# A change to a kernel

A Trainium2 kernel in raw Bass. Each change is traced through the code before it is run; then its result is given, and at the end why.

## The inputs

From the reference program:

~~~python
kernel_name = 'mk_vit_tower_d2_tok_img768_r4_dcd939'
~~~

The reference program's inputs, by name, type and shape:

~~~text
x: float32 [8, 3, 128, 128]
L0_tok_W: float32 [192, 768]
L0_tok_b: float32 [192]
L0_attn_w_inp: float32 [1, 192, 576]
L0_attn_b_inp: float32 [576]
L0_attn_w_out: float32 [1, 192, 192]
L0_attn_b_out: float32 [192]
L0_attn_omega: float32 [16, 16]
L0_ffn_Wg: float32 [192, 4]
L0_ffn_bg: float32 [4]
L0_ffn_Wge: float32 [4, 192, 8]
L0_ffn_bge: float32 [4, 8]
L0_ffn_W1: float32 [32, 192, 768]
L0_ffn_b1: float32 [32, 768]
L0_ffn_W2: float32 [32, 768, 192]
L0_ffn_b2: float32 [32, 192]
L1_attn_Wq: float32 [192, 192]
L1_attn_bq: float32 [192]
L1_attn_Wk: float32 [192, 192]
L1_attn_bk: float32 [192]
L1_attn_Wv: float32 [192, 192]
L1_attn_bv: float32 [192]
L1_attn_Wo: float32 [192, 192]
L1_attn_bo: float32 [192]
L1_ffn_gate_weight: float32 [8, 192]
L1_ffn_gate_bias: float32 [8]
L1_ffn_w1: float32 [8, 128, 192]
L1_ffn_w2: float32 [8, 192, 128]
L1_ffn_w3: float32 [8, 128, 192]
L1_ffn_sw1: float32 [128, 192]
L1_ffn_sw2: float32 [192, 128]
L1_ffn_sw3: float32 [128, 192]
~~~

## The kernel

This version passes the check below. Parts that the changes do not touch are left out, as marked.

~~~python
import math
from contextlib import ExitStack, nullcontext
import numpy as np
import concourse.bass as bass
from concourse import mybir
F32 = mybir.dt.float32
I32 = mybir.dt.int32
U32 = mybir.dt.uint32
F16 = mybir.dt.float16
BF16 = mybir.dt.bfloat16
ALU = mybir.AluOpType
ACT = mybir.ActivationFunctionType
X = mybir.AxisListType.X
P = 128
NIMG, NCH, IMG, PATCH = 8, 3, 128, 16
SIDE = IMG // PATCH
SEQ = SIDE * SIDE
TOK = NIMG * SEQ
NT = TOK // P
IPT = P // SEQ
D = 192
DA, DB = P, D - P
PD = NCH * PATCH * PATCH
KP = PD // P
H, HD = 12, 16
HPAD = 32
HG = P // HPAD
HB = H // HG
NPAIR = H // 2
VW = HD + 1
LN_EPS = 1e-5
RFM_EPS = 1e-6
G, EG = 4, 8
NE = G * EG
# ... lines 35 to 47 stand in the diff
N1 = E1 + 1
BIG = 1.0e30
BANK = 512
# ... lines 51 to 57 stand in the diff
NCONST = _at
def shape_constants():
    c = np.zeros((P, NCONST), np.float32)
    def put(name, a):
        c[:, CONST[name][0]:CONST[name][1]] = a
    row = np.arange(P)
    pos = row % SEQ
    put("ident", np.eye(P))
    put("causal", np.arange(SEQ)[None, :] >= pos[:, None])
    put("future", -BIG * (np.arange(SEQ)[None, :] > pos[:, None]))
    half = D // 2
    freq = (1.0 / (np.float32(10000.0) ** (np.arange(half, dtype=np.float32) * np.float32(2.0) / np.float32(D)))).astype(np.float32)
    ang = pos.astype(np.float32)[:, None] * freq[None, :]
    put("rope_cos", turn_pairs_apart(np.repeat(np.cos(ang), 2, axis=1)))
# ... lines 72 to 85 stand in the diff
def columns(w, twice=False, bias=None):
    out = np.zeros((P, 2, w.shape[1]), np.float32)
    out[:, 0], out[0:DB, 1] = w[0:DA], w[DA:D]
    if twice:
        out[DB:P, 1] = w[DA:D]
    if bias is not None:
# ... lines 92 to 99 left out
def laid_out(i):
# ... lines 101 to 115 left out
    b1T = np.zeros((P, KH, NE + OVPAD), np.float32)
# ... lines 117 to 121 left out
    w1 = i["L0_ffn_W1"]
    w1_tail = w1[:, DA:D].reshape(NE, DB, 2, HID // 2).transpose(0, 2, 1, 3).reshape(NE, P, HID // 2)
    w2 = i["L0_ffn_W2"].reshape(NE, KH, P, D).transpose(0, 2, 1, 3).reshape(NE, P, KH * D)
    a["experts"] = np.ascontiguousarray(np.concatenate([w1[:, 0:DA], w1_tail, w2], axis=2))
    w1, w3, w2 = (np.concatenate([i["L1_ffn_s" + n][None], i["L1_ffn_" + n]]) for n in ("w1", "w3", "w2"))
# ... lines 127 to 130 left out
def vit_tower(nc, dram, consts, out, dbg=None):
    es = ExitStack()
    with es:
        def sb(name, shape, dt=F32):
            return es.enter_context(nc.sbuf_tensor(name, shape, dt))
        def sem(name):
            return es.enter_context(nc.semaphore(name))
        xn_rows = nc.dram_tensor("xn_rows", (TOK, XW), F32).ap()
        y_picks = nc.dram_tensor("y_picks", (PICKS * TOK, D), F32).ap()
        cst = sb("cst", [P, NCONST])
# ... lines 141 to 147 stand in the diff
        wtokT = sb("wtokT", [P, KP, D])
        def views(tile, *shapes):
            out, at = [], 0
            for shape in shapes:
                n = math.prod(shape)
                v = tile[:, at:at + n]
                out.append(v.rearrange("p (a b) -> p a b", a=shape[0]) if len(shape) == 2 else v)
                at += n
# ... lines 156 to 162 stand in the diff
        wqkT0, wv0, wo0 = views(attn0_w, (3, D + 1), (2, D), (2, D))
        wqkv1, wo1, bo1 = views(attn1_in, (2, 3 * D), (2, D), (D,))
        wroute, broute, b1T, gate_wT, gate_b = views(route_in, (2, G + NE), (G + NE,), (KH, NE + OVPAD), (2, E1), (E1,))
        b1_rows, b2_rows = expert_rows[:, 0:HID], expert_rows[:, HID:HID + D]
        wo, bo = [wo0, wo1], [bo0, bo1]
# ... lines 168 to 183 left out
        probs = sb("probs", [P, NT, H, SEQ])
# ... lines 185 to 201 left out
        group_gate = sb("group_gate", [P, 2, NT, G])
        comb = sb("comb", [P, NT, NE])
        combT = sb("combT", [NE, TOK])
        extra = sb("extra", [P, 1 + NE])
        extra_sum = sb("extra_sum", [P, 1 + NE])
# ... lines 207 to 232 stand in the diff
        chosen_1 = [pick_e[:, r, 0, :].rearrange("p (t e) -> p t e", t=NT) for r in range(2)]
        score_sum, cw = sb("score_sum", [P, NT]), sb("cw", [P, NT, E1])
        rope_swap = after_probs.rearrange("p (t n) -> p t n", t=NT)
        silu = after_probs[:, 0:2 * TOK].rearrange("p (b n) -> p b n", b=2)
        gated = after_probs[:, 2 * TOK:4 * TOK].rearrange("p (b n) -> p b n", b=2)
        ps = es.enter_context(nc.psum_tensor("ps", [P, 8, BANK], F32))
        x_in_dma = [sem(f"x_in_dma{t}") for t in range(NT)]
        wtok_dma, const_dma, attn0_rows_dma, attn0_dma, attn1_dma = sem("wtok_dma"), sem("const_dma"), sem("attn0_rows_dma"), sem("attn0_dma"), sem("attn1_dma")
        pads_zeroed, rows_zeroed = sem("pads_zeroed"), sem("rows_zeroed")
        embed_mm = sem("embed_mm")
        filler_ready = sem("filler_ready")
        h_ready, hb_ready = sem("h_ready"), sem("hb_ready")
        moments, deviation = sem("moments"), sem("deviation")
        sqrt_loaded = sem("sqrt_loaded")
        xn_ready, xnT_mm, xnT_sb = sem("xn_ready"), sem("xnT_mm"), sem("xnT_sb")
        omega_step, omega_sb = sem("omega_step"), sem("omega_sb")
        w_feat_mm, w_feat_sb = sem("w_feat_mm"), sem("w_feat_sb")
        v_mm, v_sb = sem("v_mm"), sem("v_sb")
        qk_mm, feat_centred, qk_pad_ready = sem("qk_mm"), sem("feat_centred"), sem("qk_pad_ready")
        rope_sum = sem("rope_sum")
        qk_padT_mm, qk_padT_sb = sem("qk_padT_mm"), sem("qk_padT_sb")
        scores_mm, scores_read, centred, probs_exp = sem("scores_mm"), sem("scores_read"), sem("centred"), sem("probs_exp")
        probsT_mm, probsT_sb = sem("probsT_mm"), sem("probsT_sb")
        att_mm, att_ready, attT_mm, attT_sb, proj_mm = sem("att_mm"), sem("att_ready"), sem("attT_mm"), sem("attT_sb"), sem("proj_mm")
        route_dma, xn_dma = sem("route_dma"), sem("xn_dma")
        logits_mm, chosen_ready, counts_mm, count_col_mm = sem("logits_mm"), sem("chosen_ready"), sem("counts_mm"), sem("count_col_mm")
        tables_ready, onehot_ready, ids_mm, ids_sb = sem("tables_ready"), sem("onehot_ready"), sem("ids_mm"), sem("ids_sb")
        pool_may = sem("pool_may")
        gates_centred, gates_exp, comb_ready = sem("gates_centred"), sem("gates_exp"), sem("comb_ready")
        extra_col_ready, extra_at_mm, ov_onehot_ready, ov_mm, tile_info_ready = (
            sem("extra_col_ready"), sem("extra_at_mm"), sem("ov_onehot_ready"), sem("ov_mm"), sem("tile_info_ready"))
# ... lines 264 to 272 stand in the diff
        gate_mm, score_ready = sem("gate_mm"), sem("score_ready")
        up1_mm, silu_done, gated_ready, down1_mm, summed = sem("up1_mm"), sem("silu_done"), sem("gated_ready"), sem("down1_mm"), sem("summed")
# ... lines 275 to 298 stand in the diff
                    with engine.If(tiles > r * STEPS):
                        body(r + ROUNDS, r, False, tiles)
                    engine.nop()
            return tiles
        block = es.enter_context(nc.Block())
        @block.sync
        def _(sp):
            for t in range(NT):
                sp.dma_start(patchesT[:, t].rearrange("p k n -> p (k n)"), dram["patches"][:, t * KP * P:(t + 1) * KP * P]).then_inc(x_in_dma[t], 16)
            sp.dma_start(attn0_rows[:, :], dram["attn0_rows"]).then_inc(attn0_rows_dma, 16)
# ... lines 309 to 336 stand in the diff
        @block.gpsimd
        def _(pool):
            pool.memset(qk_pad[:, :, :, HD:HPAD], 0.0).then_inc(pads_zeroed, 1)
            pool.memset(v_bd[:, :, :, :], 0.0).then_inc(pads_zeroed, 1)
            pool.memset(att[:, :, D:XW], 0.0).then_inc(pads_zeroed, 1)
# ... lines 342 to 349 left out
            pool.tensor_copy(place16[:, :], const("place")).then_inc(tables_ready, 1)
            pool.tensor_copy(ident16[:, :], ident).then_inc(mask_ready, 1)
            pool.tensor_copy(future16[:, :, :], const("future").unsqueeze(1).to_broadcast([P, HB, SEQ])).then_inc(mask_ready, 1)
            pool.tensor_copy(row_codes[:, :, :, 0], const("token").unsqueeze(2).to_broadcast([P, NT, NE])).then_inc(tables_ready, 1)
            pool.wait_ge(attn0_rows_dma, 16)
            for a in range(2):
                if a == 1:
                    pool.wait_ge(attn1_dma, 16)
# ... lines 358 to 360 left out
                for t in range(NT):
                    pool.wait_ge(h_ready, h_round * NT + t + 1)
                    pool.tensor_tensor(hb[:, t], h[:, t], bo[a][:, :], ALU.add).then_inc(hb_ready, 1)
                if a == 0:
                    def gather(i, u, first=False):
                        tile, x_u = i * STEPS + u, u % RING
                        pool.wait_ge(ids_sb, tile + 1)
                        if not (first and u < RING):
                            pool.wait_ge(rowsT_mm, tile - RING + 1)
                        pool.sem_inc(pool_may, 1)
                        pool.indirect_dma_start(out=x_rows[:, x_u, :], out_offset=None, in_=xn_rows,
                                                in_offset=bass.IndirectOffsetOnAxis(ap=row_ids[:, u % STEPS, 0:1], axis=0),
                                                bounds_check=TOK - 1, oob_is_err=False).then_inc(x_dma[x_u], 16)
                    def send(i, ov_round, first, tiles):
                        for u in range(STEPS):
                            with where_tile(pool, tiles, ov_round, u):
                                with where_tile(pool, tiles, ov_round, u + IDS_AHEAD):
                                    gather(i, u + IDS_AHEAD)
                                pool.wait_ge(y_ready, i * STEPS + u + 1)
# ... lines 380 to 395 left out
        def _(act):
# ... lines 397 to 422 left out
            def features_turned(t):
                act.wait_ge(qk_padT_mm, t + 1)
                bank = TURN_BANK[0][t]
                act.activation(qk_padT[:, t].rearrange("p (b j) n -> p b (j n)", b=2), ps[:, bank:bank + 2, 0:HB * P], ACT.Identity,
                               bias=const("rfm_eps")).then_inc(qk_padT_sb, 1)
            def values_out(a, halves):
                act.wait_ge(v_mm, 2 * (a + 1))
                for g in halves:
                    for q in range(2):
                        rows = slice(q * SEQ, (q + 1) * SEQ)
# ... lines 433 to 445 left out
            def attention_1():
                for t in range(NT):
                    act.wait_ge(qk_mm, NT + t + 1)
                    act.copy(turned[:, t], ps[:, t, 0:2 * D]).then_inc(qk_sb, 1)
                for t in range(NT):
                    act.wait_ge(qk_padT_mm, NT + t + 1)
                    bank = TURN_BANK[1][t]
                    act.copy(qk_padT[:, t].rearrange("p (b j) n -> p b (j n)", b=2), ps[:, bank:bank + 2, 0:HB * P]).then_inc(qk_padT_sb, 1)
                def exponents(t):
                    act.wait_ge(centred, t + 1)
                    act.activation(probs[:, t].rearrange("p h k -> p (h k)"), probs[:, t].rearrange("p h k -> p (h k)"),
                                   ACT.Exp, scale=float(HD) ** -0.5).then_inc(probs_exp, 1)
                def probs_turned(t):
                    act.wait_ge(probsT_mm, t + 1)
                    bank = OUT_BANK[t]
                    act.copy(probsT[:, t].rearrange("p (b j) n -> p b (j n)", b=2), ps[:, bank:bank + 2, 0:HB * P]).then_inc(probsT_sb, 1)
# ... lines 462 to 475 left out
            act.activation(gates[:, 1, :], gates[:, 1, :], ACT.Exp).then_inc(gates_exp, 1)
            def gelus(i, ov_round, first, tiles):
                for u in range(STEPS):
                    tile = i * STEPS + u
# ... lines 480 to 495 stand in the diff
            turned_tokens(3)
            act.wait_ge(gate_mm, 1)
            act.activation(score[:, :, :].rearrange("p (t b) e -> p b t e", b=2), ps[:, 4:8:2, 0:NT // 2 * E1].rearrange("p b (t e) -> p b t e", e=E1),
                           ACT.Sigmoid).then_inc(score_ready, 1)
            def silus(n, u, first=False):
# ... lines 501 to 511 left out
        def _(pe):
            def keep_busy(n, bank, cols=2 * P):
                for _ in range(n):
                    nc.tensor.matmul(ps[:, bank, 0:cols], filler[:, 0:P], filler[:, 0:cols], start=True, stop=True)
# ... lines 516 to 549 left out
            def values_with_bias_row(wv):
                w = wv.rearrange("p c (j q d) -> p c q j d", q=2, d=HD)
                values_main(w)
                rows = slice(0, DB + 1)
# ... lines 554 to 584 left out
            def scores_by_key(t):
                for j in range(HB):
                    for b in range(IPT):
                        for i in range(HG):
                            rows, cols, half = slice(i * HPAD, (i + 1) * HPAD), slice(b * SEQ, (b + 1) * SEQ), slice(i % 2 * SEQ, (i % 2 + 1) * SEQ)
# ... lines 590 to 592 left out
            def attention_0():
                pe.wait_ge(w_feat_sb, 4)
                rows = slice(0, DB + 1)
# ... lines 596 to 629 left out
            def attention_1():
# ... lines 631 to 639 left out
                def scores(t):
# ... lines 641 to 643 left out
                    bank, at = t // 2 * HG, t % 2 * (BANK // 2)
                    for i in range(HG):
                        nc.tensor.matmul(ps[:, bank + i, at:at + HB * SEQ], ident16[:, :], future16[:, :, :].rearrange("p j k -> p (j k)"), start=True, stop=False, skip_group_check=True)
                    for i in range(HG):
                        for j in range(HB):
                            for b in range(IPT):
                                rows, cols = slice(i * HPAD, (i + 1) * HPAD), slice(b * SEQ, (b + 1) * SEQ)
# ... lines 651 to 697 left out
            for t in range(NT):
                rows = slice(t % 2 * DB, (t % 2 + 1) * DB)
# ... lines 700 to 704 left out
            nc.tensor.matmul(seen[:, 0:NT], const("before"), chosen[:, :, :], start=True, stop=False)
# ... lines 706 to 710 left out
            for t in range(NT):
                last = nc.tensor.matmul(ps[0:NE, 6, 0:1], chosen[:, t, :], const("ones", P, 1), start=(t == 0), stop=(t == NT - 1))
            last.then_inc(count_col_mm, 1)
            def ids_in(i, step, ov_round=None):
                tile, b = i * STEPS + step, step % 2
# ... lines 716 to 724 stand in the diff
                pe.wait_ge(x_dma[x_u], 16 * (i * (STEPS // RING) + u // RING + 1))
# ... lines 726 to 778 stand in the diff
            rows_in(0, 1)
# ... lines 780 to 788 stand in the diff
            pe.wait_ge(pick_diag_ready, NT)
            for t in range(NT):
                pe.wait_ge(y_back_dma[t], 16)
                for k in range(PICKS):
                    last = nc.tensor.matmul(ps[:, 2 * t, 0:D], pick_diag[:, k, t, :], y_back[:, t, k, :], start=False, stop=(k == PICKS - 1))
                last.then_inc(picks_mm, 1)
            turn_tokens(2)
            pe.wait_ge(attn1_dma, 16)
            for t in range(NT):
                rows, cols = slice(0, DB + 1), slice(t * P, (t + 1) * P)
                pe.wait_ge(xnT_sb, 2 * NT + (NT if t == 3 else t + 1))
                nc.tensor.matmul(ps[:, t, 0:2 * D], xnT[:, 0, cols], wqkv1[:, 0, 0:2 * D], start=True, stop=False)
                nc.tensor.matmul(ps[:, t, 0:2 * D], xnT[rows, 1, cols], wqkv1[rows, 1, 0:2 * D], start=False, stop=True).then_inc(qk_mm, 1)
# ... lines 802 to 804 left out
            pe.wait_ge(ffn_dma, 16)
# ... lines 806 to 810 left out
            for t in range(NT):
                rows = slice(t % 2 * DB, (t % 2 + 1) * DB)
                last = nc.tensor.matmul(gate_out(t), xnT[rows, 1, t * P:(t + 1) * P], gate_wT[rows, 1, :], start=False, stop=True, skip_group_check=True)
            last.then_inc(gate_mm, 1)
            def up1(n, u, first=False):
# ... lines 816 to 820 left out
                for m in range(2):
                    rows = slice(m * DB, (m + 1) * DB)
# ... lines 823 to 845 left out
        def _(dve):
            steps = [0]
            def step(ins):
                steps[0] += 1
                ins.then_inc(dve_step, 1)
                return steps[0]
            def after(n):
                dve.wait_ge(dve_step, n)
# ... lines 854 to 905 left out
            def values_out(a, halves):
                dve.wait_ge(v_mm, 2 * (a + 1))
                for g in halves:
                    for q in range(2):
                        rows = slice(q * SEQ, (q + 1) * SEQ)
# ... lines 911 to 927 left out
            def top2(jobs):
                def each(ins):
                    after([step(ins(*job)) for job in jobs][-1])
                for r in range(2):
                    src = (lambda v, rest: rest) if r else (lambda v, rest: v)
# ... lines 933 to 954 left out
            dve.tensor_tensor(chosen[:, :, :].rearrange(by_group, g=G), sel_e[:, :, :], by_expert(sel_g[:, :, :]), ALU.mult).then_inc(chosen_ready, 1)
            dve.tensor_tensor(gates[:, 1, :], best[:, 1, :], best[:, 0, :], ALU.subtract).then_inc(gates_centred, 1)
            dve.wait_ge(tables_ready, 2)
            codes = row_codes[:, :, :, 1].rearrange(by_group, g=G)
# ... lines 959 to 961 left out
            step(dve.memset(extra[:, 0:1], 0.0))
            dve.wait_ge(counts_mm, 1)
            count, place = ps[:, 7, NT * NE:(NT + 1) * NE], ps[:, 7, 0:NT * NE].rearrange("p (t e) -> p t e", t=NT)
            after(step(dve.scalar_tensor_tensor(out=home_place[:, :, :], in0=place, scalar=1.0, in1=chosen[:, :, :], op0=ALU.add, op1=ALU.mult)))
            after(codes_done)
            def mark(i, step_, ov_round=None):
# ... lines 968 to 980 stand in the diff
                dve.wait_ge(ids_mm, tile + 1)
                if not (first and step_ < STEPS):
                    dve.wait_ge(y_dma[step_ % RING], 16 * (i * (STEPS // RING) + step_ // RING - 1))
                dve.tensor_tensor(row_ids[:, step_ % STEPS, :], ps[:, step_ % 2, 2 * P:2 * P + 2], const("no_row"), ALU.add).then_inc(ids_sb, 1)
            def rows_out(u):
                dve.tensor_copy(x_rowsT[:, u % 2], ps[:, u % 2, 0:2 * P].rearrange("p (c n) -> p c n", c=2)).then_inc(rowsT_sb, 1)
            mark(0, 0)
            for u in range(1, IDS_AHEAD):
# ... lines 989 to 1010 stand in the diff
            step(dve.tensor_tensor(extra_end[:, :], extra_at[:, :], extra_col[:, :], ALU.add))
            after(step(dve.tensor_scalar(ov_from[:, :], const("index", NE), extra_at[:, 0:1], None, ALU.is_ge)))
# ... lines 1013 to 1019 stand in the diff
                dve.wait_ge(gates_exp, 1)
                after(step(dve.tensor_scalar(gate_sum[:, :], gates[:, 1, :], 1.0, None, ALU.add)))
                after(step(dve.reciprocal(gates[:, 0, :], gate_sum[:, :])))
                after(step(dve.tensor_tensor(gates[:, 1, :], gates[:, 1, :], gates[:, 0, :], ALU.mult)))
# ... lines 1024 to 1030 left out
            def pick_diagonals(k):
                after(weighted[0])
                dve.tensor_tensor(pick_diag[:, k], ident.unsqueeze(1).to_broadcast([P, NT, P]),
                                  pick_w[:, k * NT:(k + 1) * NT].unsqueeze(2).to_broadcast([P, NT, P]), ALU.mult).then_inc(pick_diag_ready, 1)
            def combine_weights():
# ... lines 1036 to 1041 left out
                step(dve.tensor_tensor(group_gate[:, 0], group_gate[:, 0], group_gate[:, 1], ALU.add))
                after(step(dve.tensor_tensor(work[0], work[0], work[1], ALU.add)))
                dve.tensor_tensor(comb[:, :, :].rearrange(by_group, g=G), work[0], by_expert(group_gate[:, 0]), ALU.mult).then_inc(comb_ready, 1)
            def results(i, ov_round, first, tiles):
                for u in range(STEPS):
# ... lines 1047 to 1057 stand in the diff
                            pick_diagonals(u - 3)
                        dve.wait_ge(down_mm, i * STEPS + u + 1)
# ... lines 1060 to 1065 stand in the diff
                dve.tensor_tensor(h[:, t], ps[:, 2 * t, 0:D], h[:, t], ALU.add).then_inc(h_ready, 1)
                token_moments(2, t)
            layer_norm(2)
            def rotate(t):
                x2 = turned[:, t].rearrange("p (a h r e) -> p a h r e", a=2, r=2, e=HD // 2)
# ... lines 1071 to 1077 left out
                dve.tensor_tensor(qk_pad[:, t, :, 0:HD], fexp[:, t], rope_swap[:, t, 0:2 * D].rearrange("p (h f) -> p h f", f=HD), ALU.add).then_inc(qk_pad_ready, 1)
            def centre(t):
                dve.wait_ge(scores_mm, NT + t // 2 * 2 + 2)
                bank, at = t // 2 * HG, t % 2 * (BANK // 2)
                src = ps[:, bank:bank + HG, at:at + HB * SEQ].rearrange("p i (j k) -> p i j k", j=HB)
                top = rowmax[:, t].rearrange("p (i j) -> p i j", i=HG)
                after(step(dve.tensor_reduce(top, src, X, ALU.max)))
                dve.tensor_tensor(probs[:, t].rearrange("p (j i) k -> p i j k", i=HG), src, top.unsqueeze(3).to_broadcast([P, HG, HB, SEQ]), ALU.subtract).then_inc(centred, 1)
# ... lines 1086 to 1118 left out
            def add_expert(n, u):
                dve.wait_ge(down1_mm, n + 1)
                dve.wait_ge(summed, n)
                for t in range(NT):
                    ins = dve.scalar_tensor_tensor(out=h[:, t], in0=ps[:, 6 - 2 * u + t // 2, (t % 2) * D:(t % 2 + 1) * D],
# ... lines 1124 to 1129 left out
            for g in range(2):
                hg = h[:, 2 * g:2 * g + 2, :]
                ins = dve.tensor_tensor(hg, ps[:, 6 + g, 0:2 * D].rearrange("p (t d) -> p t d", t=2), hg, ALU.add)
# ... lines 1133 to 1141 left out
TILE_INFO = 2
COMB_STEPS = (4, 5)
# ... lines 1144 to 1149 left out
def kernel(**inputs):
# ... lines 1151 to 1154 left out
    dram = {name[3:]: nc.dram_tensor(name, a.shape, F32, kind="ExternalInput").ap() for name, a in arrays.items()}
# ... lines 1156 to 1160 left out
~~~

## The check

Each version is built for the chip and then run in the instruction-level simulator with its race detector on. The run must end, and the outputs must be finite and agree with the reference within bounds. A version can fail by a data race, a semaphore race, a deadlock, NaN or inf, wrong values, a read of memory that it has not written, or a refusal by the build. The simulator fills memory that was never written with NaN and refuses most reads of bytes that still belong to an earlier tile.

## Change 1, to the kernel above

~~~diff
--- before.py
+++ after.py
@@ -35,13 +35,20 @@
 HID = 768
 KH = HID // P
 PICKS = 4
-NOV = (TOK * PICKS) // P - 1
+SLOTS = 64
+PAIR = P // SLOTS
 XW = D + DB
 RING = 4
 STEPS = 8
-ROUNDS = NE // STEPS
-OV_ROUNDS = -(-NOV // STEPS)
-OVPAD = (OV_ROUNDS + 1) * STEPS
+PASSES = NE // PAIR
+ROUNDS = PASSES // STEPS
+MORE = TOK // SLOTS - 1
+OV_PASSES = (TOK * PICKS) // P
+NOV = OV_PASSES * PAIR
+OV_ROUNDS = OV_PASSES // STEPS
+OVPAD = (OV_ROUNDS + 1) * STEPS * PAIR
+W1_COLS = HID + HID // 2
+W_COLS = W1_COLS + KH * D
 IDS_AHEAD = 4
 HOT_AHEAD = 5
 E1, INTER = 8, 128
@@ -51,7 +58,7 @@
 CONST = {}
 _at = 0
 for _name, _w in (("ident", P), ("causal", SEQ), ("future", SEQ), ("rope_cos", D), ("rope_sin", D),
-                  ("before", P), ("earlier", EG), ("place", P),
+                  ("before", P), ("earlier", EG), ("place", SLOTS),
                   ("ones", P), ("index", NOV), ("row", 1), ("token", NT), ("y_row", NT), ("no_row", 2), ("ov_first", OVPAD), ("ln_eps", 1), ("rfm_eps", 1)):
     CONST[_name] = (_at, _at + _w)
     _at += _w
@@ -72,14 +79,14 @@
     put("rope_sin", turn_pairs_apart(np.stack([-np.sin(ang), np.sin(ang)], axis=2).reshape(P, D)))
     put("before", row[:, None] < row[None, :])
     put("earlier", EG - np.arange(EG)[None, :])
-    put("place", 1 + np.arange(P)[None, :])
+    put("place", 1 + np.arange(SLOTS)[None, :])
     put("ones", 1.0)
     put("index", np.arange(NOV)[None, :])
     put("row", row[:, None])
     put("token", row[:, None] + P * np.arange(NT)[None, :] - TOK)
     put("y_row", PICKS * (row[:, None] + P * np.arange(NT)[None, :] - TOK))
     put("no_row", np.array([TOK, PICKS * TOK])[None, :])
-    put("ov_first", P * np.arange(OVPAD)[None, :])
+    put("ov_first", SLOTS * np.arange(OVPAD)[None, :])
     put("ln_eps", LN_EPS)
     put("rfm_eps", np.where(row % HPAD < HD, RFM_EPS, 0.0)[:, None])
     return c
@@ -141,7 +148,8 @@
         def const(name, rows=P, cols=None):
             a, b = CONST[name]
             return cst[0:rows, a:(b if cols is None else a + cols)]
-        ffn1 = sb("ffn1", [P, N1 * (3 * P + D)])
+        late_in = sb("late_in", [P, 9 * D + N1 * (3 * P + D)])
+        attn1_in, ffn1 = late_in[:, 0:9 * D], late_in[:, 9 * D:]
         w13T = ffn1[:, 0:2 * N1 * P].rearrange("p (e m d) -> p e m d", e=N1, m=2)
         w13T_tail = ffn1[:, 2 * N1 * P:3 * N1 * P].rearrange("p (e c) -> p e c", e=N1)
         w2T = ffn1[:, 3 * N1 * P:].rearrange("p (e d) -> p e d", e=N1)
@@ -156,7 +164,6 @@
             return out
         attn0_rows = sb("attn0_rows", [P, 2 * D + P])
         attn0_w = sb("attn0_w", [P, 3 * (D + 1) + 4 * D])
-        attn1_in = sb("attn1_in", [P, 9 * D])
         route_in = sb("route_in", [P, 3 * (G + NE) + KH * (NE + OVPAD) + 3 * E1])
         expert_rows = sb("expert_rows", [NE, HID + D])
         btok, omega_raw, bo0 = views(attn0_rows, (D,), (P,), (D,))
@@ -207,26 +214,31 @@
         home_place = sb("home_place", [P, NT, NE], F16)
         ov_shift = sb("ov_shift", [P, NE])
         ov_place = sb("ov_place", [P, NT, NE])
-        place16 = sb("place16", [P, P], F16)
+        place16 = sb("place16", [P, SLOTS], F16)
         ident16, future16 = sb("ident16", [P, P], BF16), sb("future16", [P, HB, SEQ], BF16)
         onehot = sb("onehot", [P, 2, NT, P], F16)
         row_codes = sb("row_codes", [P, NT, NE, 2], F16)
+        ov_codes = sb("ov_codes", [P, 2, PAIR, NT, 2], F16)
         row_ids = sb("row_ids", [P, STEPS, 2], U32)
         extra_col, extra_at, extra_end = sb("extra_col", [NE, 1]), sb("extra_at", [NE, 1]), sb("extra_end", [NE, 1])
         ov_from, ov_onehot = sb("ov_from", [NE, NOV]), sb("ov_onehot", [NE, NOV])
-        tile_expert, ov_tiles = sb("tile_expert", [1, OVPAD], I32), sb("ov_tiles", [1, 1], I32)
+        tile_expert, ov_passes = sb("tile_expert", [1, OVPAD], I32), sb("ov_passes", [1, 1], I32)
+        more_tiles, more_passes, pass_count = sb("more_tiles", [P, NE, MORE]), sb("more_passes", [1, OV_PASSES]), sb("pass_count", [1, 1])
         pick_g, pick_e = sb("pick_g", [P, 2, NT, G]), sb("pick_e", [P, 2, NT, NE])
         pick_gates = sb("pick_gates", [P, PICKS, NT, G])
         pick_w = sb("pick_w", [P, PICKS * NT])
-        expert_w = sb("expert_w", [P, RING, HID + HID // 2 + KH * D])
-        w1, w1_tail = expert_w[:, :, 0:HID], expert_w[:, :, HID:HID + HID // 2]
-        w2 = expert_w[:, :, HID + HID // 2:].rearrange("p u (c d) -> p u c d", c=KH)
+        expert_w = sb("expert_w", [P, 4 * W_COLS])
+        after_probs = probs[:, :, :, :].rearrange("p t h k -> p (t h k)")
+        weights = [expert_w[:, n * W_COLS:(n + 1) * W_COLS] for n in range(4)] + [late_in[:, n * W_COLS:(n + 1) * W_COLS] for n in range(3)] + [after_probs[:, 0:W_COLS]]
+        w1 = [w[:, 0:HID] for w in weights]
+        w1_tail = [w[:, HID:W1_COLS] for w in weights]
+        w2 = [w[:, W1_COLS:].rearrange("p (c d) -> p c d", c=KH) for w in weights]
+        raw = after_probs[:, W_COLS:W_COLS + HID]
         x_rows = sb("x_rows", [P, RING, XW])
         after_exp = fexp[:, :, :, :].rearrange("p t h f -> p (t h f)")
         x_rowsT = after_exp[:, 0:4 * P].rearrange("p (b c n) -> p b c n", b=2, c=2)
         y_rows = after_exp[:, 4 * P:4 * P + RING * D].rearrange("p (u n) -> p u n", u=RING)
         hidden = turned[:, :, :].rearrange("p t n -> p (t n)").rearrange("p (b c n) -> p b c n", b=2, c=KH)
-        after_probs = probs[:, :, :, :].rearrange("p t h k -> p (t h k)")
         y_back = qk_padT[:, :, :, :].rearrange("p t j n -> p t (j n)").rearrange("p t (k d) -> p t k d", k=PICKS)
         score, biased = sb("score", [P, NT, E1]), sb("biased", [P, NT, E1])
         group_sum, shut = sb("group_sum", [P, NT, G]), sb("shut", [P, NT, G])
@@ -264,9 +276,9 @@
         b1T_sb = sem("b1T_sb")
         combT_sb = sem("combT_sb")
         pick_diag_ready, picks_mm = sem("pick_diag_ready"), sem("picks_mm")
-        w_dma, x_dma, y_dma = ([sem(f"{n}{u}") for u in range(RING)] for n in ("w_dma", "x_dma", "y_dma"))
-        rowsT_mm, rowsT_sb, up_mm, gelu_done, down_mm, y_ready = (
-            sem("rowsT_mm"), sem("rowsT_sb"), sem("up_mm"), sem("gelu_done"), sem("down_mm"), sem("y_ready"))
+        w1_dma, w2_dma, x_dma, y_dma = ([sem(f"{n}{u}") for u in range(RING)] for n in ("w1_dma", "w2_dma", "x_dma", "y_dma"))
+        rowsT_mm, rowsT_sb, up_mm, raw_sb, rawT_mm, gelu_done, down_mm, y_ready = (
+            sem("rowsT_mm"), sem("rowsT_sb"), sem("up_mm"), sem("raw_sb"), sem("rawT_mm"), sem("gelu_done"), sem("down_mm"), sem("y_ready"))
         y_back_dma = [sem(f"y_back_dma{t}") for t in range(NT)]
         ffn_dma = sem("ffn_dma")
         qk_sb, rope_cos_part, mask_ready = sem("qk_sb"), sem("rope_cos_part"), sem("mask_ready")
@@ -275,24 +287,24 @@
         dve_step = sem("dve_step")
         out_dma = sem("out_dma")
         ident = const("ident")
-        def number_of_ov_tiles(engine):
+        def number_of_ov_passes(engine):
             engine.wait_ge(tile_info_ready, TILE_INFO)
-            return engine.value_load(ov_tiles[0:1, 0:1], min_val=0, max_val=NOV)
+            return engine.value_load(ov_passes[0:1, 0:1], min_val=0, max_val=OV_PASSES)
         def where_tile(engine, tiles, ov_round, step):
             if ov_round is None or (isinstance(ov_round, int) and ov_round * STEPS + step < 0):
                 return nullcontext()
             return engine.If(tiles > ov_round * STEPS + step)
         def is_overflow(ov_round, step):
             return ov_round is not None and not (isinstance(ov_round, int) and ov_round * STEPS + step < 0)
-        def expert_of(engine, i, ov_round, step):
+        def expert_of(engine, i, ov_round, step, q):
             if not is_overflow(ov_round, step):
-                return i * STEPS + step
-            return engine.value_load(tile_expert[0:1, bass.ds(ov_round * STEPS + step, 1)], min_val=0, max_val=NE - 1)
+                return i * (STEPS * PAIR) + step * PAIR + q
+            return engine.value_load(tile_expert[0:1, bass.ds(ov_round * (STEPS * PAIR) + step * PAIR + q, 1)], min_val=0, max_val=NE - 1)
+        def slots_of(q):
+            return slice(q * SLOTS, (q + 1) * SLOTS)
         def rounds(engine, body):
             body(0, None, True, None)
-            with engine.Fori(1, ROUNDS - 1) as i:
-                body(i, None, False, None)
-            tiles = number_of_ov_tiles(engine)
+            tiles = number_of_ov_passes(engine)
             body(ROUNDS - 1, -1, False, tiles)
             with engine.If(tiles > 0):
                 with engine.Fori(0, OV_ROUNDS) as r:
@@ -309,28 +321,44 @@
             sp.dma_start(attn0_w[:, :], dram["attn0_w"]).then_inc(attn0_dma, 16)
             sp.dma_start(route_in[:, :], dram["route_in"]).then_inc(route_dma, 16)
             sp.dma_start(expert_rows[:, :], dram["expert_rows"]).then_inc(route_dma, 16)
-            def load_expert(e, u, done):
-                sp.dma_start(expert_w[:, u, :], dram["experts"][bass.ds(e, 1), :, :].rearrange("a p n -> (a p) n")).then_inc(done, 16)
-            for u in range(RING):
-                load_expert(u, u, w_dma[u])
+            def load_pair(i, ov_round, u, cols, done):
+                for q in range(PAIR):
+                    e = expert_of(sp, i, ov_round, u, q)
+                    sp.dma_start(weights[u % RING * PAIR + q][:, cols], dram["experts"][bass.ds(e, 1), :, cols].rearrange("a p n -> (a p) n")).then_inc(done[u % RING], 16)
+            def load_first(i, ov_round, u):
+                load_pair(i, ov_round, u, slice(0, W1_COLS), w1_dma)
+            def load_second(i, ov_round, u):
+                load_pair(i, ov_round, u, slice(W1_COLS, W_COLS), w2_dma)
+            for u in range(RING // 2):
+                load_first(0, None, u)
+                load_second(0, None, u)
             sp.wait_ge(xn_ready, 2 * NT)
             rows = xn_rows.rearrange("(t p) d -> p t d", p=P)
             sp.dma_start(rows[:, :, 0:D], xn[:, :, 0:D]).then_inc(xn_dma, 16)
             sp.dma_start(rows[:, :, D:XW], xn[:, :, DA:D]).then_inc(xn_dma, 16)
-            sp.dma_start(attn1_in[:, :], dram["attn1_in"]).then_inc(attn1_dma, 16)
-            sp.dma_start(ffn1[:, :], dram["ffn1_in"]).then_inc(ffn_dma, 16)
+            for u in range(RING // 2, RING):
+                load_first(0, None, u)
+                load_second(0, None, u)
+            sp.wait_ge(up_mm, 1)
+            load_first(0, None, RING)
             def feed(i, ov_round, first, tiles):
                 for u in range(STEPS):
                     with where_tile(sp, tiles, ov_round, u):
+                        with where_tile(sp, tiles, ov_round, u + 1 + RING):
+                            sp.wait_ge(up_mm, i * STEPS + u + 2)
+                            load_first(i, ov_round, u + 1 + RING)
                         with where_tile(sp, tiles, ov_round, u + RING):
                             sp.wait_ge(down_mm, i * STEPS + u + 1)
-                            load_expert(expert_of(sp, i, ov_round, u + RING), u % RING, w_dma[u % RING])
+                            load_second(i, ov_round, u + RING)
             tiles = rounds(sp, feed)
+            sp.wait_ge(down_mm, tiles + PASSES)
+            sp.dma_start(attn1_in, dram["attn1_in"]).then_inc(attn1_dma, 16)
             for u in range(RING):
-                sp.wait_ge(y_dma[u], 16 * ((tiles + (NE + RING - 1 - u)) // RING))
+                sp.wait_ge(y_dma[u], 16 * ((tiles + (PASSES + RING - 1 - u)) // RING))
             y_tok = y_picks.rearrange("(t p k) d -> t p (k d)", p=P, k=PICKS)
             for t in range(NT):
                 sp.dma_start(y_back[:, t].rearrange("p k d -> p (k d)"), y_tok[t]).then_inc(y_back_dma[t], 16)
+            sp.dma_start(ffn1, dram["ffn1_in"]).then_inc(ffn_dma, 16)
             sp.wait_ge(summed, N1)
             sp.dma_start(out.rearrange("(t i) s d -> (i s) t d", t=NT), h[:, :, :]).then_inc(out_dma, 16)
             sp.wait_ge(out_dma, 16)
@@ -480,16 +508,18 @@
                     if first and u == 1:
                         act.wait_ge(ov_mm, 1)
                         act.copy(b1T[:, :, NE:NE + NOV], ps[:, 7, 256:256 + KH * NOV].rearrange("p (c e) -> p c e", c=KH)).then_inc(b1T_sb, 1)
-                        act.copy(tile_expert[0:1, 0:NOV], ps[0:1, 7, 384:384 + NOV]).then_inc(tile_info_ready, 1)
+                        act.copy(tile_expert[0:1, 0:NOV], ps[0:1, 7, 256 + KH * NOV:256 + (KH + 1) * NOV]).then_inc(tile_info_ready, 1)
                     with where_tile(act, tiles, ov_round, u):
-                        act.wait_ge(up_mm, tile + 1)
-                        if first and u in COMB_STEPS:
-                            at = 2 * P * COMB_STEPS.index(u)
-                            act.copy(combT[:, at:at + 2 * P].rearrange("e (b n) -> e b n", b=2), ps[0:NE, 2 + 2 * (u % 2):4 + 2 * (u % 2), 3 * P:4 * P]).then_inc(combT_sb, 1)
-                        for c in range(KH):
-                            last = act.activation(hidden[:, u % 2, c, :], ps[:, 2 + 2 * (u % 2) + c // 3, (c % 3) * P:(c % 3 + 1) * P], ACT.Gelu,
-                                                  bias=b1T[:, c, bass.ds(tile, 1)])
-                        last.then_inc(gelu_done, 1)
+                        for half in range(2):
+                            act.wait_ge(rawT_mm, 2 * tile + half + 1)
+                            if first and u in COMB_STEPS:
+                                at = P * (2 * COMB_STEPS.index(u) + half)
+                                act.copy(combT[:, at:at + P], ps[0:NE, 4 + half, 3 * P:4 * P]).then_inc(combT_sb, 1)
+                            for c in range(KH // 2):
+                                for q in range(PAIR):
+                                    last = act.activation(hidden[:, u % 2, half * (KH // 2) + c, slots_of(q)], ps[:, 4 + half, c * P + q * SLOTS:c * P + (q + 1) * SLOTS],
+                                                          ACT.Gelu, bias=b1T[:, half * (KH // 2) + c, bass.ds(tile * PAIR + q, 1)])
+                            last.then_inc(gelu_done, 1)
             rounds(act, gelus)
             turned_tokens(2)
             attention_1()
@@ -716,9 +746,12 @@
                 pe.wait_ge(onehot_ready, tile + 1)
                 if not (isinstance(tile, int) and tile < 2):
                     pe.wait_ge(ids_sb, tile - 1)
-                one = bass.ds(expert_of(pe, i, ov_round, step), 1)
+                if not (isinstance(tile, int) and tile < IDS_AHEAD):
+                    pe.wait_ge(rowsT_sb, tile - 1)
                 for t in range(NT):
-                    last = nc.tensor.matmul(ps[:, b, 2 * P:2 * P + 2], onehot[:, b, t, :], row_codes[:, t, one, :], start=(t == 0), stop=(t == NT - 1))
+                    for q in range(PAIR):
+                        codes = ov_codes[:, b, q, t] if is_overflow(ov_round, step) else row_codes[:, t, expert_of(pe, i, ov_round, step, q)]
+                        last = nc.tensor.matmul(ps[slots_of(q), b, 2 * P:2 * P + 2], onehot[:, b, t, slots_of(q)], codes, start=(t == 0), stop=(t == NT - 1))
                 last.then_inc(ids_mm, 1)
             def rows_in(i, u):
                 b, x_u = u % 2, u % RING
@@ -726,53 +759,66 @@
                 for c in range(2):
                     last = nc.tensor.transpose(ps[:, b, c * P:(c + 1) * P], x_rows[:, x_u, c * P:(c + 1) * P], ident)
                 last.then_inc(rowsT_mm, 1)
-            def up_in(i, u, first=False):
-                buf, w_u = u % 2, u % RING
-                pe.wait_ge(w_dma[w_u], 16 * (i * (STEPS // RING) + u // RING + 1))
+            def up_in(i, u):
+                buf, w_u = u % 2, u % RING * PAIR
+                pe.wait_ge(w1_dma[u % RING], 16 * PAIR * (i * (STEPS // RING) + u // RING + 1))
                 pe.wait_ge(rowsT_sb, i * STEPS + u + 1)
                 for half in range(2):
-                    for c in range(KH // 2):
-                        nc.tensor.matmul(ps[:, 2 + 2 * buf + half, c * P:(c + 1) * P], w1[:, w_u, (c + 3 * half) * P:(c + 3 * half + 1) * P],
-                                         x_rowsT[:, buf, 0, :], start=(c == 0), stop=False, skip_group_check=True)
+                    for q in range(PAIR):
+                        nc.tensor.matmul(ps[slots_of(q), 2 + half, 0:HID // 2], x_rowsT[:, buf, 0, slots_of(q)],
+                                         w1[w_u + q][:, half * (HID // 2):(half + 1) * (HID // 2)], start=True, stop=False, skip_group_check=True)
+                for q in range(PAIR):
+                    for half in range(2):
+                        rows = slice(half * DB, (half + 1) * DB)
+                        last = nc.tensor.matmul(ps[slots_of(q), 2 + half, 0:HID // 2], x_rowsT[rows, buf, 1, slots_of(q)],
+                                                w1_tail[w_u + q][rows, :], start=False, stop=True, skip_group_check=True)
+                last.then_inc(up_mm, 1)
+            def turn_raw(i, u, first=False):
+                pe.wait_ge(raw_sb, i * STEPS + u + 1)
                 if first and u in COMB_STEPS:
                     pe.wait_ge(comb_ready, 1)
-                    for half in range(2):
-                        nc.tensor.matmul(ps[0:NE, 2 + 2 * buf + half, 3 * P:4 * P], comb[:, 2 * COMB_STEPS.index(u) + half, :], ident,
-                                         start=False, stop=True, skip_group_check=True)
-                for c in range(KH // 2):
-                    for half in range(2):
-                        rows = slice(half * DB, (half + 1) * DB)
-                        last = nc.tensor.matmul(ps[:, 2 + 2 * buf + half, c * P:(c + 1) * P], w1_tail[rows, w_u, c * P:(c + 1) * P],
-                                                x_rowsT[rows, buf, 1, :], start=False, stop=True, skip_group_check=True)
-                last.then_inc(up_mm, 1)
+                for half in range(2):
+                    if first and u in COMB_STEPS:
+                        nc.tensor.transpose(ps[0:NE, 4 + half, 3 * P:4 * P], comb[:, 2 * COMB_STEPS.index(u) + half, :], ident)
+                    for c in range(KH // 2):
+                        at = (half * (KH // 2) + c) * P
+                        last = nc.tensor.transpose(ps[:, 4 + half, c * P:(c + 1) * P], raw[:, at:at + P], ident)
+                    last.then_inc(rawT_mm, 1)
             def experts(i, ov_round, first, tiles):
                 for u in range(STEPS):
                     with where_tile(pe, tiles, ov_round, u):
                         with where_tile(pe, tiles, ov_round, u + 1):
-                            up_in(i, u + 1, first)
+                            up_in(i, u + 1)
                         with where_tile(pe, tiles, ov_round, u + IDS_AHEAD):
                             ids_in(i, u + IDS_AHEAD, ov_round)
-                        with where_tile(pe, tiles, ov_round, u + 2):
-                            rows_in(i, u + 2)
                         if first and u == 0:
                             pe.wait_ge(ov_onehot_ready, 1)
-                            for c in range(KH):
-                                nc.tensor.matmul(ps[:, 7, 256 + c * NOV:256 + (c + 1) * NOV], b1_rows[:, c * P:(c + 1) * P], ov_onehot[:, :], start=True, stop=True)
-                            nc.tensor.matmul(ps[0:1, 7, 384:384 + NOV], const("row", NE), ov_onehot[:, :], start=True, stop=True).then_inc(ov_mm, 1)
                         if first and u == 1:
                             pe.wait_ge(tile_info_ready, TILE_INFO)
                             pe.wait_ge(b1T_sb, 1)
-                        pe.wait_ge(gelu_done, i * STEPS + u + 1)
                         if not (first and u < 2):
                             pe.wait_ge(y_ready, i * STEPS + u - 1)
+                        pe.wait_ge(w2_dma[u % RING], 16 * PAIR * (i * (STEPS // RING) + u // RING + 1))
                         for c in range(KH):
-                            last = nc.tensor.matmul(ps[:, 6 + u % 2, 0:D], hidden[:, u % 2, c, :], w2[:, u % RING, c, :], start=(c == 0), stop=(c == KH - 1))
+                            if c % (KH // 2) == 0:
+                                pe.wait_ge(gelu_done, i * (2 * STEPS) + 2 * u + c // (KH // 2) + 1)
+                            for q in range(PAIR):
+                                last = nc.tensor.matmul(ps[slots_of(q), 6 + u % 2, 0:D], hidden[:, u % 2, c, slots_of(q)], w2[u % RING * PAIR + q][:, c, :],
+                                                        start=(c == 0), stop=(c == KH - 1))
                         last.then_inc(down_mm, 1)
+                        if first and u == 0:
+                            for c in range(KH):
+                                nc.tensor.matmul(ps[:, 7, 256 + c * NOV:256 + (c + 1) * NOV], b1_rows[:, c * P:(c + 1) * P], ov_onehot[:, :], start=True, stop=True)
+                            nc.tensor.matmul(ps[0:1, 7, 256 + KH * NOV:256 + (KH + 1) * NOV], const("row", NE), ov_onehot[:, :], start=True, stop=True).then_inc(ov_mm, 1)
+                        with where_tile(pe, tiles, ov_round, u + 1):
+                            turn_raw(i, u + 1, first)
+                        with where_tile(pe, tiles, ov_round, u + 3):
+                            rows_in(i, u + 3)
             pe.wait_ge(tables_ready, 2)
             for u in range(IDS_AHEAD):
                 ids_in(0, u)
                 keep_busy(1, 5, P)
-            keep_busy(5, 5)
+            keep_busy(1, 5)
             pe.wait_ge(ids_sb, 3)
             rows_in(0, 0)
             pe.wait_ge(ids_sb, 4)
@@ -780,9 +826,11 @@
             up_in(0, 0)
             pe.wait_ge(extra_col_ready, 1)
             nc.tensor.matmul(ps[0:NE, 6, 1:2], const("before", NE, NE), extra_col[:, :], start=True, stop=True).then_inc(extra_at_mm, 1)
+            turn_raw(0, 0)
+            rows_in(0, 2)
             tiles = rounds(pe, experts)
-            pe.wait_ge(y_ready, tiles + NE)
-            pe.wait_ge(combT_sb, 2)
+            pe.wait_ge(y_ready, tiles + PASSES)
+            pe.wait_ge(combT_sb, 4)
             for t in range(NT):
                 nc.tensor.matmul(ps[:, 2 * t, 0:D], combT[:, t * P:(t + 1) * P], b2_rows[:, :], start=True, stop=False)
             keep_busy(1, 7)
@@ -968,13 +1016,18 @@
                 tile, b = i * STEPS + step_, step_ % 2
                 if not (isinstance(tile, int) and tile < 2):
                     dve.wait_ge(ids_mm, tile - 1)
-                where = place16[:, :].unsqueeze(1).to_broadcast([P, NT, P])
-                one = bass.ds(expert_of(dve, i, ov_round, step_), 1)
                 if is_overflow(ov_round, step_):
-                    ins = dve.scalar_tensor_tensor(out=onehot[:, b], in0=ov_place[:, :, one].to_broadcast([P, NT, P]),
-                                                   scalar=const("ov_first")[:, bass.ds(ov_round * STEPS + step_, 1)], in1=where, op0=ALU.subtract, op1=ALU.is_equal)
+                    where = place16[:, :].unsqueeze(1).to_broadcast([P, NT, SLOTS])
+                    for q in range(PAIR):
+                        one = bass.ds(expert_of(dve, i, ov_round, step_, q), 1)
+                        dve.tensor_copy(ov_codes[:, b, q].unsqueeze(2), row_codes[:, :, one, :])
+                        ins = dve.scalar_tensor_tensor(out=onehot[:, b, :, slots_of(q)], in0=ov_place[:, :, one].to_broadcast([P, NT, SLOTS]),
+                                                       scalar=const("ov_first")[:, bass.ds(ov_round * (STEPS * PAIR) + step_ * PAIR + q, 1)], in1=where,
+                                                       op0=ALU.subtract, op1=ALU.is_equal)
                 else:
-                    ins = dve.tensor_tensor(onehot[:, b], home_place[:, :, one].to_broadcast([P, NT, P]), where, ALU.is_equal)
+                    two = bass.ds(expert_of(dve, i, ov_round, step_, 0), PAIR)
+                    ins = dve.tensor_tensor(onehot[:, b].rearrange("p t (q n) -> p t q n", q=PAIR), home_place[:, :, two].unsqueeze(3).to_broadcast([P, NT, PAIR, SLOTS]),
+                                            place16[:, :].unsqueeze(1).unsqueeze(1).to_broadcast([P, NT, PAIR, SLOTS]), ALU.is_equal)
                 ins.then_inc(onehot_ready, 1)
             def ids_out(i, step_, first=False):
                 tile = i * STEPS + step_
@@ -989,22 +1042,27 @@
                 mark(0, u)
                 ids_out(0, u - 1, True)
             ids_out(0, IDS_AHEAD - 1, True)
-            def extra_tiles(dst, src):
-                after(step(dve.tensor_scalar(dst, src, float(P), None, ALU.is_gt)))
-                for m in range(2, NT):
-                    ins = dve.scalar_tensor_tensor(out=dst, in0=src, scalar=float(m * P), in1=dst, op0=ALU.is_gt, op1=ALU.add)
-                    if m < NT - 1:
-                        after(step(ins))
-                return ins
+            def raw_out(i, u):
+                dve.wait_ge(up_mm, i * STEPS + u + 1)
+                dve.tensor_copy(raw.rearrange("p (h n) -> p h n", h=2), ps[:, 2:4, 0:HID // 2]).then_inc(raw_sb, 1)
+            thresholds = const("ov_first")[:, 1:1 + MORE]
             dve.wait_ge(count_col_mm, 1)
-            extra_tiles(extra_col[:, :], ps[0:NE, 6, 0:1]).then_inc(extra_col_ready, 1)
+            after(step(dve.tensor_tensor(more_tiles[0:NE, 0, :], ps[0:NE, 6, 0:1].to_broadcast([NE, MORE]), thresholds[0:NE], ALU.is_gt)))
+            dve.tensor_reduce(extra_col[:, :], more_tiles[0:NE, 0, :], X, ALU.add).then_inc(extra_col_ready, 1)
+            dve.wait_ge(extra_col_ready, 1)
             dve.wait_ge(rowsT_mm, 1)
             rows_out(0)
-            after(step(extra_tiles(extra[:, 1:1 + NE], count)))
+            after(step(dve.tensor_tensor(more_tiles[:, :, :], count.unsqueeze(2).to_broadcast([P, NE, MORE]), thresholds.unsqueeze(1).to_broadcast([P, NE, MORE]), ALU.is_gt)))
+            after(step(dve.tensor_reduce(extra[:, 1:1 + NE], more_tiles[:, :, :], X, ALU.add)))
             after(step(dve.tensor_tensor_scan(extra_sum[:, :], const("ones", P, 1 + NE), extra[:, :], 0.0, ALU.mult, ALU.add)))
             dve.wait_ge(rowsT_mm, 2)
             rows_out(1)
-            dve.tensor_copy(ov_tiles[0:1, 0:1], extra_sum[0:1, NE:NE + 1]).then_inc(tile_info_ready, 1)
+            after(step(dve.tensor_scalar(more_passes[:, :], const("index", 1).rearrange("p (n q) -> p n q", q=PAIR)[:, :, 0], extra_sum[0:1, NE:NE + 1], None, ALU.is_lt)))
+            after(step(dve.tensor_reduce(pass_count[:, :], more_passes[:, :], X, ALU.add)))
+            dve.tensor_copy(ov_passes[0:1, 0:1], pass_count[:, :]).then_inc(tile_info_ready, 1)
+            raw_out(0, 0)
+            dve.wait_ge(rowsT_mm, 3)
+            rows_out(2)
             mark(0, HOT_AHEAD - 1)
             dve.wait_ge(extra_at_mm, 1)
             after(step(dve.tensor_copy(extra_at[:, :], ps[0:NE, 6, 1:2])))
@@ -1013,7 +1071,7 @@
             dve.scalar_tensor_tensor(out=ov_onehot[:, :], in0=const("index", NE), scalar=extra_end[:, 0:1], in1=ov_from[:, :],
                                      op0=ALU.is_lt, op1=ALU.mult).then_inc(ov_onehot_ready, 1)
             def ov_places():
-                after(step(dve.tensor_scalar(ov_shift[:, :], extra_sum[:, 0:NE], float(P), float(P), ALU.mult, ALU.subtract)))
+                after(step(dve.tensor_scalar(ov_shift[:, :], extra_sum[:, 0:NE], float(SLOTS), float(SLOTS), ALU.mult, ALU.subtract)))
                 after(step(dve.tensor_tensor(ov_place[:, :, :], home_place[:, :, :], ov_shift[:, :].unsqueeze(1).to_broadcast([P, NT, NE]), ALU.add)))
                 after(step(dve.tensor_tensor(ov_place[:, :, :], ov_place[:, :, :], chosen[:, :, :], ALU.mult)))
             def pick_weights():
@@ -1047,11 +1105,10 @@
                     with where_tile(dve, tiles, ov_round, u):
                         with where_tile(dve, tiles, ov_round, u + HOT_AHEAD):
                             mark(i, u + HOT_AHEAD, ov_round)
-                        with where_tile(dve, tiles, ov_round, u + 2):
-                            dve.wait_ge(rowsT_mm, i * STEPS + u + 3)
-                            with where_tile(dve, tiles, ov_round, u + IDS_AHEAD):
-                                ids_out(i, u + IDS_AHEAD, first)
-                            rows_out(u)
+                        with where_tile(dve, tiles, ov_round, u + 1):
+                            raw_out(i, u + 1)
+                        with where_tile(dve, tiles, ov_round, u + IDS_AHEAD):
+                            ids_out(i, u + IDS_AHEAD, first)
                         if first and u < 3:
                             (pick_weights, combine_weights, ov_places)[u]()
                         if first and 3 <= u < 3 + PICKS:
@@ -1060,6 +1117,9 @@
                         if not (first and u < RING):
                             dve.wait_ge(y_dma[u % RING], 16 * (i * (STEPS // RING) + u // RING))
                         dve.tensor_copy(y_rows[:, u % RING, :], ps[:, 6 + u % 2, 0:D]).then_inc(y_ready, 1)
+                        with where_tile(dve, tiles, ov_round, u + 3):
+                            dve.wait_ge(rowsT_mm, i * STEPS + u + 4)
+                            rows_out(u + 3)
             rounds(dve, results)
             for t in range(NT):
                 dve.wait_ge(picks_mm, t + 1)
~~~

### Trace

1. The diff, in order.
- Constants: SLOTS=64, PAIR=2, PASSES=16, ROUNDS=2, MORE=7, OV_PASSES=16, NOV=32, OV_ROUNDS=2, OVPAD=48, W1_COLS=1152, W_COLS=2304. `place` has 64 columns, and `ov_first` steps by 64.
- Memory: `late_in` joins `attn1_in` and `ffn1`. `weights` are 8 slots over `expert_w`, `late_in` and `after_probs`, and `raw` is the end of `after_probs`. New: `ov_codes`, `more_tiles`, `more_passes`, `pass_count`.
- Semaphores: `w1_dma`, `w2_dma`, `raw_sb`, `rawT_mm`.
- `rounds`: the middle `Fori` goes.
- SP: split weight loads; `attn1_in` and `ffn1` are loaded late.
- ACT: gelu reads banks 4 and 5 in halves.
- PE: tokens become the stationary operand of up (banks 2, 3), `turn_raw` fills banks 4 and 5, and ids and down are split by partition halves.
- DVE: new `mark`, `raw_out`, overflow counts, and a new order in `results`.

2. Sizes. `late_in` has 9·192 + 9·576 = 1728 + 5184 = 6912 columns, exactly 3·2304. `probs` has 4·12·64 = 3072, and weights[7] plus `raw` need 2304 + 768 = 3072. Bank 7 holds counts in 0:160, b1T in 256:448 and the expert row in 448:480, all below 512. Net SBUF growth is about 1.6 KB (`more_tiles` 896 B, b1T 576 B, small ones); the total cannot be formed from the printed lines.

3. Are the aliases free when written? Slots 4 to 7 are first loaded after `sp.wait_ge(xn_ready, 2 * NT)`, after attention 0. `attn1_in` is reloaded after `down_mm >= tiles + PASSES`, so no up or down still reads it. Its readers (PE, and Pool for a == 1) wait on `attn1_dma`. `ffn1` follows later on SP, guarded by `ffn_dma`. Other readers in left-out lines cannot be judged.

4. Weight ring. At tile t, SP waits `up_mm >= t+2` and loads the first part of tile t+5 into slot (t+1)%4, whose last reader is up(t+1). The second part of t+4 waits `down_mm >= t+1`. PE waits 32·(t//4+1): tile 0 at 32, tile 4 at 64, tile 8 at 96. Can a later DMA fill an earlier count? The next pair is issued only after the consumer that waited on the full count, so no. The wait on `up_mm` t+2 is inside the guard for t+5, so a tile that does not exist is never awaited.

5. Up arithmetic. Output [64, 384] in banks 2 and 3 comes from `x_rowsT[:, buf, 0, slots]` and 384 weight columns. The tail uses rows half·64, where x has the duplicated 64 columns and `w1_tail` has the matching half. Could two row tiles meet in one bank? Tail half 0 writes only bank 2 and half 1 only bank 3. The two q groups are in different quadrants, so by the Trainium skill's PSUM page their `first_mm` clears are independent; this also covers the q-interleaved down and ids groups.

6. `raw`. DVE writes raw(t+1) after `up_mm >= t+2`. PE issued turn_raw(t) before up(t+1), and the TensorE page has matmuls completing in program order, so the old reads are done. Up(t+1) overwrites banks 2 and 3 only after turn_raw(t) waited `raw_sb >= t+1`. turn_raw(t+1) comes after down(t), which waited `gelu_done` 2t+2, so ACT has left banks 4 and 5. `hidden` is safe too: gelu(t) follows turn_raw(t), which follows down(t-1).

7. Banks 0 and 1. ids_in(u+4) writes bank u%2 after `ids_sb >= u+3` and `rowsT_sb >= u+3`, so rows_out(u+2) has finished there. rows_in(u+3) writes the other bank, after a gather that needed ids_out(u+3). DVE may be in ids_out(u+4), bank u%2: no collision. rows_out(u+3) overwrites the buffer of up(u+1), whose `up_mm` raw_out(u+1) awaited.

8. Start. PE: ids 0 to 3, rows 0 and 1, up 0, extra_at, turn_raw(0), rows 2. DVE: extra_col, rows_out 0, the sums, rows_out 1, `ov_passes`, raw_out 0, rows_out 2 on `rowsT_mm >= 3`, mark 4, then extra_at. Does any pair wait in a circle? up(0) needs rowsT_sb 1, turn_raw(0) needs raw_sb 1, rows 2 needs nothing later from DVE; PE step 0 needs rowsT_sb 2 and 3, onehot_ready 5 and ov_onehot, all in DVE's preamble, and its turn_raw(1) needs raw_sb 2, which DVE's step 0 gives after up(1). No circle.

9. Middle, u=3. DVE: mark 8, raw_out 4 (up 4 needs rowsT_sb 5, given at step 1), ids_out 7 (its onehot marked at step 2), then down_mm 4. PE ends with turn_raw 4, comb and rows 6. `comb_ready` came from DVE step 1. Pool's gather 6 needed rowsT_mm 3 and ids_sb 7 from step 2. `combT_sb` reaches 4 (two steps, two halves), covering columns 0:512. The order holds.

10. Bank 7 and the moved matmuls. ov matmuls run after down(0), with `ov_onehot_ready` already awaited, so DVE has finished with the counts. ACT reads after `ov_mm`; down(1) waits `tile_info_ready` 2 and `b1T_sb`. Bank 6 column 1 is read before `ov_onehot_ready`, hence before down(0).

11. Overflow counts. Thresholds are 64..448: a count of 512 gives 7 extras. Passes count the even indices below the total, thus ceil(total/2). With an odd total the second half takes expert 0 (the empty one-hot gives 0). Could it match a token? Its place is at most 64k for expert 0's k extras, less 64·total, so at most 0, while place16 starts at 1. No duplicate row results. Total overflow is at most 32, as NOV.

12. New DVE operations. The `more_tiles` rewrite follows a wait on `extra_col_ready`. `pass_count` steps are each awaited. `ov_codes` of buffer b is rewritten after `ids_mm >= tile-1`, past its last reader; only the last instruction increments, and the VectorE queue is strict FIFO. One PSUM input at most is used each time. The `mark` operands have at most three free dims.

13. Last trips. In body(1, -1), u=3 on SP reaches step 8: `tile_expert` index -16+16+q = q, loaded after TILE_INFO. Gelu bias for overflow pass n is 32+2n+q, matching b1T's columns NE onward. `row_ids` for tile t waits scatter t-8. Final y_dma counts, (tiles+19-u)//4, equal the tiles per slot.

14. No fault is found in the printed lines. The riskiest new access is the single `raw` buffer, closed by `pe.wait_ge(raw_sb, i * STEPS + u + 1)` with PE's program order. What remains is the handling of interleaved groups on partition halves, and unseen aliases. The forecast is that the version passes.

Verdict before the run: it passes the check (chance of passing: 77 in 100).

### Result

The version passed the check.

## Why change 1 passed

A near version failed with a data race:

~~~text
PsumBankConflict: PSUM bank conflict (core 0): PE WRITE(ps) and the earlier DVE READ(ps) both use PSUM bank 6, partitions 0-31, and nothing orders them: the earlier instruction is DVE instruction #132 and engine PE is only synchronized with DVE instructions through #131.
Prior Instruction I-6254 : DVE TensorCopy wait:S[extra_at_mm]>=1 out=[dt.float32@extra_at_set:[[1, 32], [1, 1]]] in=[dt.float32@ps_set+3073:[[4096, 32], [1, 1]]]  update:S[dve_step]++1
[cut]
~~~

From that version to this one:

~~~diff
--- before.py
+++ after.py
@@ -792,4 +792,6 @@
                         with where_tile(pe, tiles, ov_round, u + IDS_AHEAD):
                             ids_in(i, u + IDS_AHEAD, ov_round)
+                        if first and u == 0:
+                            pe.wait_ge(ov_onehot_ready, 1)
                         if first and u == 1:
                             pe.wait_ge(tile_info_ready, TILE_INFO)
@@ -806,5 +808,4 @@
                         last.then_inc(down_mm, 1)
                         if first and u == 0:
-                            pe.wait_ge(ov_onehot_ready, 1)
                             for c in range(KH):
                                 nc.tensor.matmul(ps[:, 7, 256 + c * NOV:256 + (c + 1) * NOV], b1_rows[:, c * P:(c + 1) * P], ov_onehot[:, :], start=True, stop=True)
~~~

The easiest break is at the first down projection. The change moves the `b1_rows` matmuls behind `down(0)`, but leaves `pe.wait_ge(ov_onehot_ready, 1)` in front of it.

That wait does two jobs. DVE reads `ps[0:NE, 6, 1:2]` into `extra_at` before the operation that increments `ov_onehot_ready`. `down(0)` writes `ps[slots_of(q), 6 + u % 2, 0:D]`, which is bank 6, and for `first and u < 2` it has no `y_ready` wait. `gelu_done` comes from ACT; the DVE work behind it (`raw_out(0, 0)`) comes before this read, so it does not order the read.

The near version waits only after `last.then_inc(down_mm, 1)`. Its message names the read: `ps_set+3073` is 6·512 + 1, bank 6 column 1, 32 partitions, waiting on `extra_at_mm`. The PE write is likely `down(0)`; its id is not printed. PE was synchronized through DVE #131, likely `mark(0, HOT_AHEAD - 1)`, just before the copy, through `onehot_ready`.

The deciding rule is in the message and the Trainium skill's PSUM page: accesses by two engines to one bank and quadrant need an order, even at different addresses. By that page the collision can raise an error and spoil data on a chip (not run).

The trace in hindsight. The forecast was right. Step 10 decided it: column 1 of bank 6 is read before `ov_onehot_ready`, and PE awaits that before `down(0)`. Step 14 ranked `raw` as riskiest, but the near version broke on bank 6.

Recounted: 6912 columns for `late_in`, 3072 for `probs`, bank 7 used up to column 480 (0:160 and 256:480), about 1616 B of growth, and 32 extras at most.

The result settles, for the build and the simulator, step 14's doubts about interleaved groups and unseen aliases, and the space total that step 2 could not form. Steps 3 and 14 rested partly on left-out lines. Step 12 took the order of the uncounted `ov_codes` copy from the queue being FIFO; the simulator's pass does not settle that for a chip.

To carry over. When matmuls are moved past another PSUM write, check whether the wait that fed them also orders that write behind another engine's read of the same bank, even in a different column.
